# A change to a kernel

A Trainium2 kernel in raw Bass. Each change is traced through the code before it is run; then its result is given, and at the end why.

## The inputs

From the reference program:

~~~python
kernel_name = 'mk_seq_postln_d1_jaxref_r8_3d4cdb'
~~~

The reference program's inputs, by name, type and shape:

~~~text
L0_attn_hidden_states: float32 [4, 256, 512]
L0_attn_qkv_w: float32 [12288, 512]
L0_attn_out_w: float32 [512, 4096]
L0_attn_gate_w: float32 [4096, 512]
L0_attn_norm_w: float32 [4096]
L0_ffn_base_W: float32 [512, 512]
L0_ffn_base_b: float32 [512]
L0_ffn_router_W: float32 [15, 512]
L0_ffn_router_b: float32 [15]
L0_ffn_A: float32 [8, 16, 512]
L0_ffn_B: float32 [8, 512, 16]
L0_ffn_expert_map: int32 [15]
~~~

## The kernel

This version passes the check below. Parts that the changes do not touch are left out, as marked.

~~~python
import numpy as np
import concourse.bass as bass
from concourse import mybir
from concourse.alu_op_type import AluOpType as ALU
from contextlib import ExitStack
FP32 = mybir.dt.float32
FP32R = mybir.dt.float32r
I32 = mybir.dt.int32
ACT = mybir.ActivationFunctionType
AX = mybir.AxisListType
P = 128
BATCH, SEQ, HID = 4, 256, 512
TOK = BATCH * SEQ
TT = TOK // P
HEADS, BLOCK = 32, 32
KT = HID // P
HG = 4
GROUPS = HEADS // HG
W = 512
U = 256
# ... lines 21 to 26 stand in the diff
NB = 8
UNIT = {1: 0, 5: 1, 6: 2, 2: 3, 7: 4, 3: 5, 4: 6}
RING = 16
SLOT = {"first_a": 0, "first_b": 4, "qk0": 0, "va": 7, "vb": 14, "oa": 5, "ob": 9, "g01": 13, "qk1": 4, "g23": 11, "qk2": 2, "qk3": 9}
LOADS0 = ["first", "first_a", "first_b", "g01", "qk1", "g23", "qk2", "qk3"]
LOADS = ["qk0", "va", "vb", "oa", "ob", "g01", "qk1", "g23", "qk2", "qk3"]
LAST_GROUP = {"g01": "qk1", "qk1": "qk2", "g23": "qk3", "qk2": "g01", "qk3": "g23"}
STAGED = [0, 3, 5, 7]
TAIL_LOAD = len(LOADS0) + (GROUPS - 1) * len(LOADS)
NLOADS = TAIL_LOAD + 5
TAIL_O, TAIL_BASE = 0, 8
# ... lines 38 to 40 left out
TAIL_BANK = [4, 5, 6, 7, 0, 1, 2, 3]
FFN_BANK = [0, 1, 2, 3, 7, 6, 0, 1]
# ... lines 43 to 57 left out
def build(nc, stream, xt, x, decay, norm_w, base_b, lora_router, router_b, expert_map, ident_in, ones_in, fresh_in, out):
    ctx = ExitStack()
    with ctx:
        def sb(name, shape, dt=FP32):
            return ctx.enter_context(nc.sbuf_tensor(name, shape, dt))
        def sem(name):
            return ctx.enter_context(nc.semaphore(name))
        stage = sb("stage", [P, 2, 8, U])
        wh = sb("wh", [P, RING, U], FP32R)
        wl = sb("wl", [P, RING, U], FP32R)
        xh = sb("xh", [P, 7, TOK], FP32R)
        xl = sb("xl", [P, 7, TOK], FP32R)
        q2 = sb("q2", [P, 2, TOK], FP32R)
        qh, ql = q2[:, 0, :], q2[:, 1, :]
        kh = sb("kh", [P, TOK], FP32R)
        kl = sb("kl", [P, TOK], FP32R)
        v = sb("v", [P, TT, W])
# ... lines 75 to 81 left out
        stg = sb("stg", [P, 4, W])
        first_out, c22_pre, c12_pre, p5s = stg[:, 0, :], stg[:, 1, :], stg[:, 2, :], stg[:, 3, :]
        sfull = sb("sfull", [P, 2, W])
        sq = sb("sq", [P, W])
        bb = sq[:, :]
        sqacc = sb("sqacc", [P, 2, W])
        acc = sb("acc", [P, TT, HID])
# ... lines 89 to 109 left out
        above = sb("above", [P, HG, NROUTE])
        equal = sb("equal", [P, HG, NROUTE])
        taken = sb("taken", [P, HG, NROUTE])
        wsum = sb("wsum", [P, HG, NEXP])
        def flat(ap):
# ... lines 115 to 123 stand in the diff
        quad = acc[:, :, :].rearrange("p t n -> p (t n)").rearrange("p (q n) -> p q n", q=4)
        bch_h = flat(vh[:, :, :])[:, 0:W]
        bch_l = flat(vl[:, :, :])[:, 0:W]
        x8h, x8l = flat(vh[:, :, :]), flat(vl[:, :, :])
        w0h = yh[:, :, :, :].rearrange("p s a n -> p (s a n)").rearrange("p (u n) -> p u n", n=U)
        w0l = yl[:, :, :, :].rearrange("p s a n -> p (s a n)").rearrange("p (u n) -> p u n", n=U)
        ps = ctx.enter_context(nc.psum_tensor("ps", [P, 8, W], FP32))
        B0, B1, B2, B5, S_B = 0, 1, 2, 3, 4
        x_in = [sem(f"x_in{i}") for i in range(8)]
        w_in = [sem(f"w_in{i}") for i in range(2)]
        res_in = [sem(f"res_in{t}") for t in range(TT)]
        zeros_set, x_hi, x_lo, x_sum = sem("zeros_set"), sem("x_hi"), sem("x_lo"), sem("x_sum")
        d_done, d_out = sem("d_done"), sem("d_out")
        t_in = [sem(f"t_in{i}") for i in range(2)]
        t_part, t_sum, t_hi, t_lo = sem("t_part"), sem("t_sum"), sem("t_hi"), sem("t_lo")
        bias_in = sem("bias_in")
        dec_in = [sem(f"dec_in{i}") for i in range(2)]
        const_in, ar_in = sem("const_in"), sem("ar_in")
        stored = [sem(f"stored{t}") for t in range(TT)]
        p_done = {i: sem(f"p{i}_done") for i in range(1, 8)}
        cp01, cp5, cp12 = sem("cp01"), sem("cp5"), sem("cp12")
        c12_added, c22_added = sem("c12_added"), sem("c22_added")
        c11_out, c21_out, c12_out, c22_out = sem("c11_out"), sem("c21_out"), sem("c12_out"), sem("c22_out")
        q0_hi, q1_hi = sem("q0_hi"), sem("q1_hi")
        q0_lo, q1_lo, k0_lo, k1_lo = sem("q0_lo"), sem("q1_lo"), sem("k0_lo"), sem("k1_lo")
        k0_hi, k1_hi = sem("k0_hi"), sem("k1_hi")
        v_hi, v_lo = sem("v_hi"), sem("v_lo")
        s_parts = sem("s_parts")
        sc_done, s_full, s_hi, s_lo = sem("sc_done"), sem("s_full"), sem("s_hi"), sem("s_lo")
        att_done, sq_done, sq_added = sem("att_done"), sem("sq_done"), sem("sq_added")
        att_part, att_full = sem("att_part"), sem("att_full")
        y_done, y_hi, y_lo = sem("y_done"), sem("y_hi"), sem("y_lo")
# ... lines 156 to 161 stand in the diff
        ss_done, meansq_done, rms_done, power_set = sem("ss_done"), sem("meansq_done"), sem("rms_done"), sem("power_set")
        acc_scaled, x_added, last_added, x1_done, var_done = sem("acc_scaled"), sem("x_added"), sem("last_added"), sem("x1_done"), sem("var_done")
        affine_done, ln1_done, bias_added = sem("affine_done"), sem("ln1_done"), sem("bias_added")
        pool_step = sem("pool_step")
        tr_done, tr_hi, tr_lo = sem("tr_done"), sem("tr_hi"), sem("tr_lo")
        hl_done, shifted, exp_done, hw_done = sem("hl_done"), sem("shifted"), sem("exp_done"), sem("hw_done")
        ht_done, ht_hi, ht_lo = sem("ht_done"), sem("ht_hi"), sem("ht_lo")
        ffn_done, ffn_read, out_ready = sem("ffn_done"), sem("ffn_read"), sem("out_ready")
        dve_step = sem("dve_step")
        block = ctx.enter_context(nc.Block())
        def half(i):
            return slice(i * W, i * W + W)
        def tile(t):
            return slice(t * P, t * P + P)
        def att_banks(e, c0, c1):
            return ps[:, S_B + 2 * e:S_B + 2 * e + 2, c0:c1]
        def by_batch(ap):
            return ap.rearrange("p (b n) -> p b n", b=2)
# ... lines 180 to 186 stand in the diff
        def two_tiles(ap):
            return ap.rearrange("p (t n) -> p t n", t=2)
        def pieces(name, u0, u1):
            first = (SLOT[name] + u0) % RING
            n = u1 - u0
# ... lines 192 to 194 left out
        def wait_free(eng, g, name, part):
            n = block_no(g, 0)
            if part == "A":
                if name == "qk0":
                    eng.wait_ge(p_done[4], n - NB + G23 + 1)
                elif name == "va":
                    eng.wait_ge(p_done[4], n - NB + QK2 + 1)
                elif name == "vb":
                    eng.wait_ge(p_done[4], n - NB + QK3 + 1)
                elif name == "oa":
                    eng.wait_ge(p_done[5], n + V1 + 1)
                elif name == "ob":
                    eng.wait_ge(p_done[3], n + V1 + 1)
                elif name == "g01" and g > 0:
                    eng.wait_ge(p_done[4], n + V1 + 1)
                elif name == "qk1":
# ... lines 211 to 214 left out
                elif name == "g23":
                    eng.wait_ge(p_done[1], n + G01 + 1)
                elif name == "qk2":
                    eng.wait_ge(p_done[4], n + G01 + 1)
                elif name == "qk3":
                    eng.wait_ge(p_done[4], n + QK1 + 1)
            else:
                if name == "qk0":
                    eng.wait_ge(p_done[7], n - NB + QK2 + 1)
                elif name == "va":
                    eng.wait_ge(p_done[7], n - NB + QK3 + 1)
                elif name == "vb":
                    eng.wait_ge(p_done[7], n + QK0 + 1)
                elif name == "g01" and g == 0:
                    eng.wait_ge(d_done, 12)
                elif name == "g23":
                    eng.wait_ge(p_done[7], n + G01 + 1)
                elif name == "qk2":
                    eng.wait_ge(p_done[7], n + QK1 + 1)
                elif name == "qk3":
                    eng.wait_ge(p_done[7], n + G23 + 1)
        @block.sync
        def _(sp):
            def block_load(m):
                s = m % 2
                if m >= 2:
                    sp.wait_ge(t_lo, 2 * (m - 2) + 2)
                sp.dma_start(stage[:, s, 0, :], stream[m, :, 0, :]).then_inc(t_in[s], 16)
                sp.dma_start(stage[:, s, 3:8:2, :], stream[m, :, 1:4, :]).then_inc(t_in[s], 16)
            def rows_load(m, n=2):
                s = m % 2
                if m >= 2:
                    sp.wait_ge(t_lo, 2 * (m - 2) + 2)
# ... lines 248 to 299 left out
            sp.dma_start(ar, lora_router).then_inc(ar_in, 16)
# ... lines 301 to 303 left out
            for t in range(TT):
                sp.wait_ge(out_ready, t + 1)
                sp.dma_start(out[tile(t), :], acc[:, t, :]).then_inc(stored[t], 16)
# ... lines 307 to 309 left out
        def _(act):
            def copy(dst, src, **kw):
                return nc.scalar.activation(dst, src, ACT.Copy, **kw)
            def sums_hi(g, name, part):
# ... lines 314 to 318 left out
                for i, (slot, before, n) in enumerate(runs):
                    ins = copy(wh[:, slot:slot + n, :], stage[:, m % 2, u0 + before:u0 + before + n, :])
                    if i == len(runs) - 1:
                        ins.then_inc(t_hi, 1)
            def rows_hi(m, slot, e, head=None):
                act.wait_ge(t_in[m % 2], 32 * ((m + 1) // 2))
                kw = {} if head is None else {"scale": nw[:, head:head + 1]}
                copy(wh[:, slot:slot + 2, :], stage[:, m % 2, 2 * e:2 * e + 2, :], **kw).then_inc(t_hi, 1)
# ... lines 327 to 331 left out
            def u2_copy(n):
# ... lines 333 to 336 left out
                copy(ps[:, B1, :], ps[:, B0, :]).then_inc(cp01, 1)
            def p5_copy(n):
# ... lines 339 to 341 left out
                copy(p5s, ps[:, B5, :]).then_inc(cp5, 1)
            def u3_copy(n):
# ... lines 344 to 348 left out
                copy(ps[:, B2, :], ps[:, B1, :]).then_inc(cp12, 1)
            def silu(dst, src, scale):
                return nc.scalar.activation(dst, src, ACT.Silu, scale=scale)
            def q0_out(n, h):
                act.wait_ge(p_done[2], n + 1)
                act.wait_ge(sc_done, max(2 * h - 1, 0))
                silu(qh[:, half(0)], ps[:, B0, :], -1.0).then_inc(q0_hi, 1)
                act.wait_ge(q1_lo, h)
                silu(first_out, ps[:, B0, :], -1.0).then_inc(c11_out, 1)
            def q1_out(n, h):
                act.wait_ge(p_done[4], n + 1)
                act.wait_ge(sc_done, 2 * h)
                silu(qh[:, half(1)], ps[:, B2, :], -1.0).then_inc(q1_hi, 1)
# ... lines 362 to 416 left out
            def values_hi(h):
# ... lines 418 to 426 left out
                copy(vh[:, :, :], v[:, :, tile(h % HG)]).then_inc(v_hi, 1)
            def scores_hi(h, e):
# ... lines 429 to 431 left out
                copy(sh[:, 2 * e:2 * e + 2, :], sfull[:, :, 0:SC]).then_inc(s_hi, 1)
            def part(h, e):
                act.wait_ge(att_done, 2 * h + e + 1)
                act.wait_ge(sq_added, 2 * h + e)
                copy(by_batch(sq[:, 0:SEQ]), att_banks(e, SEQ, SC)).then_inc(att_part, 1)
# ... lines 437 to 439 left out
            def y_split(g, t):
# ... lines 441 to 443 left out
                copy(yh[:, t % 2, :, :], y[:, :, tile(t)]).then_inc(y_hi, 1)
# ... lines 445 to 469 left out
            def x_piece(dst, i):
                act.wait_ge(x_in[i], 16)
                copy(dst, quad[:, i // 2, half(i % 2)], scale=-1.0).then_inc(x_hi, 1)
            def x_split(i, place):
                act.wait_ge(x_sum, place + 1)
                copy(xh[:, i - 1, :], y[:, place, :]).then_inc(x_hi, 1)
            def first_weights(e):
                act.wait_ge(w_in[e], 16)
                copy(w0h[:, 2 * e:2 * e + 2, :], stage[:, 0, 2 * e:2 * e + 2, :]).then_inc(t_hi, 1)
# ... lines 479 to 481 left out
            def first_group():
# ... lines 483 to 495 left out
                silu(qh[:, half(0)], ps[:, B0, :], -1.0).then_inc(q0_hi, 1)
# ... lines 497 to 503 left out
                silu(qh[:, half(1)], ps[:, B2, :], -1.0).then_inc(q1_hi, 1)
# ... lines 505 to 669 left out
            def gate_out(bank, n, product_, freed, done):
                act.wait_ge(p_done[product_], n + 1)
                act.wait_ge(gate_done, freed)
                tanh(first_out, ps[:, bank, :], -0.5).then_inc(done, 1)
# ... lines 674 to 676 left out
            def y_high(hh, e, gates):
# ... lines 678 to 680 left out
                elif hh == 2:
# ... lines 682 to 684 left out
                copy(yt[hh][0][:, half(e)], y[:, hh, half(e)]).then_inc(yt_hi, 1)
# ... lines 686 to 798 left out
            def lora_weights_hi():
                act.wait_ge(t_in[(TAIL_LOAD + 4) % 2], 32 * ((TAIL_LOAD + 5) // 2))
                act.wait_ge(att_done, 2 * HEADS)
                copy(bch_h, stage[:, (TAIL_LOAD + 4) % 2, 0:2, :].rearrange("p a n -> p (a n)")).then_inc(t_hi, 2)
            def scale_acc(t):
                nc.scalar.activation(acc[:, t, :], acc[:, t, :], ACT.Copy, scale=rms[:, t:t + 1]).then_inc(acc_scaled, 1)
            def variance(n):
# ... lines 806 to 810 left out
                nc.scalar.activation(junk[:, n % TT, :], acc[:, n % TT, :], ACT.Square, scale=HID ** -0.5, bias=centre[:, n:n + 1],
                                     accum_out=var[:, n:n + 1]).then_inc(var_done, 1)
            def normalize(n, done):
                act.wait_ge(affine_done, n + 1)
                nc.scalar.activation(acc[:, n % TT, :], acc[:, n % TT, :], ACT.Identity, scale=rstd[:, n:n + 1],
                                     bias=shift[:, n:n + 1]).then_inc(done, 1)
            def transposed(t):
# ... lines 818 to 823 stand in the diff
            def lora_transposed(f):
                act.wait_ge(ht_done, f + 1)
                nc.scalar.activation(qh[:, half(f)], ps[:, HT_BANK[f], :], ACT.Copy).then_inc(ht_hi, 1)
            act.wait_ge(rms_done, 1)
            act.wait_ge(o_added, (GROUPS - 1) * TT)
            for t in range(3, 6):
# ... lines 830 to 835 left out
            nc.scalar.activation(arh, ar, ACT.Copy).then_inc(ar_hi, 1)
# ... lines 837 to 854 left out
            normalize(5, ln1_done)
            transposed(4)
            normalize(6, ln1_done)
            variance(7)
            normalize(7, ln1_done)
            transposed(5)
# ... lines 861 to 869 stand in the diff
                normalize(TT + t, out_ready)
            for t in range(4, 7):
                variance(TT + t)
            normalize(TT + 4, out_ready)
            variance(TT + 7)
            for t in range(5, TT):
# ... lines 876 to 879 left out
        def _(dve):
            def minus(dst, full, hi):
                return nc.vector.tensor_tensor(dst, full, f32(hi), ALU.subtract)
            def sums_lo(g, name, part):
# ... lines 884 to 887 left out
                for i, (slot, before, n) in enumerate(runs):
                    ins = minus(wl[:, slot:slot + n, :], stage[:, m % 2, u0 + before:u0 + before + n, :],
                                wh[:, slot:slot + n, :])
                    if i == len(runs) - 1:
                        ins.then_inc(t_lo, 1)
            def rows_lo(m, slot, e, head=None):
                dve.wait_ge(t_hi, 2 * m + e + 1)
                full, hi, lo = stage[:, m % 2, 2 * e:2 * e + 2, :], wh[:, slot:slot + 2, :], wl[:, slot:slot + 2, :]
                if head is None:
                    ins = minus(lo, full, hi)
                else:
                    ins = nc.vector.scalar_tensor_tensor(out=lo, in0=full, scalar=nw[:, head:head + 1], in1=f32(hi),
                                                         op0=ALU.mult, op1=ALU.subtract)
                ins.then_inc(t_lo, 1)
# ... lines 902 to 905 left out
            def c22_add(n):
# ... lines 907 to 912 left out
                nc.vector.tensor_tensor(c22_pre, ps[:, B2, :], p5s, ALU.add).then_inc(c22_added, 1)
            def c12_add(n):
# ... lines 915 to 920 left out
                nc.vector.tensor_tensor(c12_pre, ps[:, B1, :], p5s, ALU.add).then_inc(c12_added, 1)
            def q0_low(n, h):
                dve.wait_ge(q0_hi, h + 1)
                dve.wait_ge(c11_out, n + 1)
                minus(ql[:, half(0)], first_out, qh[:, half(0)]).then_inc(q0_lo, 1)
            def q1_low(n, h):
                dve.wait_ge(q1_hi, h + 1)
                dve.wait_ge(c21_out, n + 1)
                minus(ql[:, half(1)], first_out, qh[:, half(1)]).then_inc(q1_lo, 1)
# ... lines 930 to 940 left out
            def mask(h, e):
# ... lines 942 to 946 left out
                part = att_banks(e, SEQ, W).rearrange("p b (a n) -> p b a n", a=2)
                nc.vector.tensor_tensor(sfull[:, :, SEQ:W].rearrange("p b (a n) -> p b a n", a=2), part,
                                        dec[:, h % 2, 0:P].unsqueeze(1).unsqueeze(1).broadcast_to([P, 2, 2, P]), ALU.mult)
                nc.vector.tensor_tensor(sfull[:, :, 0:SEQ], att_banks(e, 0, SEQ),
                                        dec[:, h % 2, :].unsqueeze(1).broadcast_to([P, 2, SEQ]), ALU.mult)\
                    .then_inc(s_parts, 1)
            def mask_sum(h, e):
                dve.wait_ge(s_parts, 2 * h + e + 1)
                nc.vector.tensor_tensor(sfull[:, :, SEQ:SC], sfull[:, :, SEQ:SC], sfull[:, :, SC:W], ALU.add)\
                    .then_inc(s_full, 1)
            def scores_lo(h, e):
                dve.wait_ge(s_hi, 2 * h + e + 1)
                minus(sl[:, 2 * e:2 * e + 2, :], sfull[:, :, 0:SC], sh[:, 2 * e:2 * e + 2, :]).then_inc(s_lo, 1)
            def add_part(h, e):
                dve.wait_ge(att_part, 2 * h + e + 1)
                nc.vector.tensor_tensor(att_banks(e, P, SEQ), att_banks(e, P, SEQ), by_batch(sq[:, 0:SEQ]), ALU.add)\
                    .then_inc(att_full, 1)
            def gated(h, e):
# ... lines 965 to 972 left out
                nc.vector.scalar_tensor_tensor(out=dst, in0=dst, scalar=1.0, in1=att_banks(e, 0, SEQ),
                                               op0=ALU.add, op1=ALU.mult).then_inc(y_done, 1)
# ... lines 975 to 977 left out
            def out_add(g, t):
# ... lines 979 to 983 left out
                nc.vector.tensor_tensor(acc[:, t, :], acc[:, t, :], ps[:, B5 if t % 2 else B0, :], ALU.add)\
# ... lines 985 to 993 left out
            def x_low(i, dst, hi):
                dve.wait_ge(x_hi, i + 1)
                nc.vector.scalar_tensor_tensor(out=dst, in0=quad[:, i // 2, half(i % 2)], scalar=-1.0, in1=f32(hi),
# ... lines 997 to 1005 left out
            def x_sum_low(i, place):
                dve.wait_ge(x_hi, 9 + place)
                minus(xl[:, i - 1, :], y[:, place, :], xh[:, i - 1, :]).then_inc(x_lo, 1)
            def first_weights(e):
                dve.wait_ge(t_hi, e + 1)
                minus(w0l[:, 2 * e:2 * e + 2, :], stage[:, 0, 2 * e:2 * e + 2, :], w0h[:, 2 * e:2 * e + 2, :])\
                    .then_inc(t_lo, 1)
            def first_low(lo, full, hi, hi_done, place, lo_done):
                dve.wait_ge(hi_done, 1)
                dve.wait_ge(d_out, place)
                minus(lo, full, hi).then_inc(lo_done, 1)
            def first_group():
                first_weights(0)
                x_low(0, xl[:, 0, half(0)], xh[:, 0, half(0)])
                x_low(1, xl[:, 0, half(1)], xh[:, 0, half(1)])
                first_weights(1)
                x_low(2, xl[:, 1, half(0)], xh[:, 1, half(0)])
                x_low(3, xl[:, 1, half(1)], xh[:, 1, half(1)])
                x_low(4, x8l[:, half(0)], x8h[:, half(0)])
                x_low(5, x8l[:, half(1)], x8h[:, half(1)])
                x_low(6, xl[:, 3, half(0)], xh[:, 3, half(0)])
                x_low(7, xl[:, 3, half(1)], xh[:, 3, half(1)])
# ... lines 1028 to 1300 left out
            def mean_square():
                dve.wait_ge(ss_done, 1)
                nc.vector.tensor_scalar(meansq[:, :], ps[:, B5, 0:TT], 4.0 / (HEADS * P), 4.0 * EPS, ALU.mult, ALU.add)\
                    .then_inc(meansq_done, 1)
            nc.vector.memset(f32(s2[:, 0, :, :]).rearrange("p b n -> p (b n)")[:, 0:W], 0.0).then_inc(zeros_set, 1)
# ... lines 1306 to 1326 left out
            def first_residual(t):
                if t < DVE_X:
                    dve.wait_ge(last_added, t + 1)
                    dve.wait_ge(res_in[t], 16)
                    nc.vector.scalar_tensor_tensor(out=acc[:, t, :], in0=acc[:, t, :], scalar=rms[:, t:t + 1],
                                                   in1=res[:, t, :], op0=ALU.mult, op1=ALU.add,
                                                   accum_out=total[:, t:t + 1]).then_inc(x1_done, 1)
                else:
                    dve.wait_ge(t_out, t + 1)
                    dve.wait_ge(x_added, t + 1 - DVE_X)
                    nc.vector.scalar_tensor_tensor(out=acc[:, t, :], in0=ps[:, TAIL_BANK[t], :],
                                                   scalar=rms[:, t:t + 1], in1=acc[:, t, :],
                                                   op0=ALU.mult, op1=ALU.add,
                                                   accum_out=total[:, t:t + 1]).then_inc(x1_done, 1)
            def transposed(t):
                dve.wait_ge(tr_hi, t + 1)
                minus(xl[:, 0:KT, tile(t)], ps[:, 4 + t % 2, :].rearrange("p (k n) -> p k n", k=KT),
                      xh[:, 0:KT, tile(t)]).then_inc(tr_lo, 1)
            each = [P, HG, NROUTE]
            def router_logits(f):
                dve.wait_ge(hl_done, f + 1)
                for b in range(2):
                    lg = hl_bank(f, b)[:, :, NEXP * RANK:NEXP * RANK + NROUTE]
                    link(nc.vector.tensor_tensor(prob[:, 2 * b:2 * b + 2, :], lg,
                                                 rb[:, :].unsqueeze(1).broadcast_to([P, 2, NROUTE]), ALU.add))
# ... lines 1352 to 1354 left out
            def router_top(f):
                dve.wait_ge(exp_done, f + 1)
                link(nc.vector.tensor_reduce(red[:, :], prob[:, :, :], AX.X, ALU.add))
# ... lines 1358 to 1362 left out
            def router_weights(f):
# ... lines 1364 to 1366 left out
                link(nc.vector.tensor_reduce(red[:, :], above[:, :, :], AX.X, ALU.add))
                link(nc.vector.tensor_tensor_scan(taken[:, :, :].rearrange("p t n -> p (t n)"), fresh[:, :],
                                                  equal[:, :, :].rearrange("p t n -> p (t n)"), 0.0,
                                                  ALU.mult, ALU.add))
                link(nc.vector.tensor_tensor(taken[:, :, :], taken[:, :, :],
                                             red[:, :].unsqueeze(2).broadcast_to(each), ALU.add))
                link(nc.vector.scalar_tensor_tensor(out=equal[:, :, :], in0=taken[:, :, :], scalar=float(NEXP),
                                                    in1=equal[:, :, :], op0=ALU.is_le, op1=ALU.mult))
                link(nc.vector.tensor_tensor(above[:, :, :], above[:, :, :], equal[:, :, :], ALU.add))
# ... lines 1376 to 1378 left out
                                             prob[:, :, :].unsqueeze(2).broadcast_to([P, HG, NEXP, NROUTE]),
                                             route[:, :, :].unsqueeze(1).broadcast_to([P, HG, NEXP, NROUTE]), ALU.mult))
                link(nc.vector.tensor_reduce(wsum[:, :, :], wexp[:, :, :, :], AX.X, ALU.add))
                for b in range(2):
                    two = slice(2 * b, 2 * b + 2)
                    nc.vector.tensor_tensor(
                        hw[:, two, :].rearrange("p t (e r) -> p t e r", e=NEXP),
                        hl_bank(f, b)[:, :, 0:NEXP * RANK].rearrange("p t (e r) -> p t e r", e=NEXP),
                        wsum[:, two, :].unsqueeze(3).broadcast_to([P, 2, NEXP, RANK]), ALU.mult).then_inc(hw_done, 1)
            def lora_transposed(f):
                dve.wait_ge(ht_hi, f + 1)
                minus(ql[:, half(f)], ps[:, HT_BANK[f], :], qh[:, half(f)]).then_inc(ht_lo, 1)
            def second_residual(t):
                dve.wait_ge(ffn_done, t + 1)
                dve.wait_ge(bias_added, t + 1)
                nc.vector.scalar_tensor_tensor(out=acc[:, t, :], in0=ps[:, FFN_BANK[t], :], scalar=1.0, in1=acc[:, t, :],
                                               op0=ALU.mult, op1=ALU.add, accum_out=total[:, TT + t:TT + t + 1])\
                    .then_inc(ffn_read, 1)
            def second_centre(t):
                n = TT + t
                dve.wait_ge(ffn_read, t + 1)
                nc.vector.tensor_scalar(centre[:, n:n + 1], total[:, n:n + 1], -1.0 / HID ** 1.5, None, ALU.mult)\
                    .then_inc(mean2_done, 1)
            def last_addition(t):
                dve.wait_ge(t_out, t + 1)
                dve.wait_ge(o_added, (GROUPS - 1) * TT)
                nc.vector.tensor_tensor(acc[:, t, :], acc[:, t, :], ps[:, TAIL_BANK[t], :], ALU.add)\
# ... lines 1406 to 1419 left out
            minus(arl, ar, arh).then_inc(ar_lo, 1)
# ... lines 1421 to 1428 left out
            dve.wait_ge(t_hi, 2 * NLOADS)
            minus(bch_l, stage[:, (TAIL_LOAD + 4) % 2, 0:2, :].rearrange("p a n -> p (a n)"), bch_h).then_inc(t_lo, 2)
            transposed(4)
            transposed(5)
            dve.wait_ge(route_set, NEXP)
            router_logits(0)
            transposed(6)
            router_top(0)
            transposed(7)
            router_weights(0)
            router_logits(1)
            lora_transposed(0)
            router_top(1)
            router_weights(1)
            second_residual(0)
            second_residual(1)
            second_centre(0)
            second_centre(1)
            lora_transposed(1)
            second_residual(2)
            second_residual(3)
            second_centre(2)
# ... lines 1451 to 1457 left out
        def _(pool):
# ... lines 1459 to 1463 left out
            def negative_mean(n):
                pool.wait_ge(x1_done, n + 1)
                nc.gpsimd.tensor_scalar(centre[:, n:n + 1], total[:, n:n + 1], -1.0 / HID ** 1.5, None, ALU.mult)\
                    .then_inc(mean_done, 1)
            def affine(n, m=1):
# ... lines 1469 to 1471 left out
                link(nc.gpsimd.tensor_scalar(var[:, tiles], var[:, tiles], EPS, None, ALU.add))
                link(nc.gpsimd.tensor_tensor(rstd[:, tiles], var[:, tiles], half_power[:, 0:m], ALU.pow))
                nc.gpsimd.tensor_tensor(shift[:, tiles], neg_mean[:, tiles], rstd[:, tiles], ALU.mult)                    .then_inc(affine_done, m)
            def add_x(t):
                pool.wait_ge(acc_scaled, t + 1 - DVE_X)
                pool.wait_ge(res_in[t], 16)
                nc.gpsimd.tensor_tensor(acc[:, t, :], acc[:, t, :], res[:, t, :], ALU.add).then_inc(x_added, 1)
            def add_bias(t):
                pool.wait_ge(bias_in, 16)
                pool.wait_ge(tr_done, t + 1)
                nc.gpsimd.tensor_tensor(acc[:, t, :], acc[:, t, :], bb, ALU.add).then_inc(bias_added, 1)
            parts = [0]
            def sums(g, name):
# ... lines 1485 to 1487 left out
                nc.gpsimd.tensor_tensor(stage[:, s, 1:5:3, :], stage[:, s, 0:6:5, :],
                                        stage[:, s, 7:8, :].broadcast_to([P, 2, U]), ALU.add).then_inc(t_part, 1)
                pool.wait_ge(t_part, parts[0] + 1)
                nc.gpsimd.tensor_tensor(stage[:, s, 2, :], stage[:, s, 1, :], stage[:, s, 5, :], ALU.add)\
# ... lines 1492 to 1494 left out
                nc.gpsimd.tensor_tensor(stage[:, s, 6, :], stage[:, s, 2, :], stage[:, s, 3, :], ALU.add)\
# ... lines 1496 to 1499 left out
            def add_squares(h, e):
# ... lines 1501 to 1505 left out
                nc.gpsimd.tensor_tensor(sqacc[:, e, :], sqacc[:, e, :], sq[:, :], ALU.add).then_inc(sq_added, 1)
# ... lines 1507 to 1510 left out
            nc.gpsimd.memset(acc[:, :, :], 0.0).then_inc(acc_zero, 1)
# ... lines 1512 to 1573 left out
        def _(pe):
            def mm3(dst, wt, mv_, start, stop):
                nc.tensor.matmul(dst, wt[0], mv_[0], start=start, stop=False)
                nc.tensor.matmul(dst, wt[0], mv_[1], start=False, stop=False)
                return nc.tensor.matmul(dst, wt[1], mv_[0], start=False, stop=stop)
            def mm3_onto(dst, wt, mv_, start, stop):
                nc.tensor.matmul(dst, wt[0], mv_[0], start=start, stop=False, skip_group_check=True)
                nc.tensor.matmul(dst, wt[0], mv_[1], start=False, stop=False, skip_group_check=True)
                return nc.tensor.matmul(dst, wt[1], mv_[0], start=False, stop=stop, skip_group_check=True)
            def features(i, bank, name, start, stop):
                slot = (SLOT[name] + UNIT[i]) % RING
                for k in range(2):
                    last = mm3_onto(ps[:, bank, :], (wh[:, slot, tile(k)], wl[:, slot, tile(k)]),
                                    (xh[:, i - 1, half(k)], xl[:, i - 1, half(k)]), start and k == 0, stop and k == 1)
                return last
            def values(i, bank, step, start, stop):
                for t in range(2):
                    dst = ps[:, bank, t * U:t * U + U]
                    tok = 2 * step + t
                    for k, name in enumerate(("va", "vb")):
                        slot = (SLOT[name] + UNIT[i]) % RING
                        xs = slice(k * W + tok * P, k * W + tok * P + P)
                        last = mm3_onto(dst, (xh[:, i - 1, xs], xl[:, i - 1, xs]), (wh[:, slot, :], wl[:, slot, :]),
# ... lines 1597 to 1599 left out
            def product(i, bank, n, start=False, stop=False):
                b = place_of(n)
                if b in (V0, V1):
                    last = values(i, bank, b - V0, start, stop)
                else:
                    last = features(i, bank, NAMES[b], start, stop)
                last.then_inc(p_done[i], 1)
            def units_ready(n, part):
                b = place_of(n)
                name = "vb" if b in (V0, V1) else NAMES[b]
                pe.wait_ge(t_lo, 2 * load_no(group_of(n), name) + (1 if part == "A" else 2))
# ... lines 1611 to 1660 left out
            def attention(h, e):
                pe.wait_ge(v_lo, h + 1)
                pe.wait_ge(s_lo, 2 * h + e + 1)
                for b in (2 * e, 2 * e + 1):
                    bank = ps[:, S_B + b, :]
# ... lines 1666 to 1672 left out
            def output(g):
                n = block_no(g, 0)
                for t in range(TT):
                    bank = B5 if t % 2 else B0
# ... lines 1677 to 1683 left out
                    for hh in range(HG):
                        if t == 0 and hh % 2 == 0:
                            pe.wait_ge(t_lo, 2 * load_no(g, "ob" if hh else "oa") + 2)
# ... lines 1687 to 1690 left out
            def plain(x_lo_first, hi, lo, unit, bank, start, stop, first=False):
                if first:
# ... lines 1693 to 1696 left out
                    pe.wait_ge(t_lo, 1)
# ... lines 1698 to 1709 left out
            def first_value(t):
# ... lines 1711 to 1715 left out
                for k in range(KT):
                    if t == 0:
                        pe.wait_ge(t_lo, 3 + k)
                    hi, lo = quarters[k // 2]
# ... lines 1720 to 1724 left out
            def first_group():
# ... lines 1726 to 1730 left out
                pe.wait_ge(t_lo, 2)
# ... lines 1732 to 1859 left out
            for i in range(WARMUP):
                nc.tensor.matmul(ps[:, 7, :], zero[:, 0:P], zero[:, 0:W], start=True, stop=True)
# ... lines 1862 to 1879 left out
            def tail_output(t, heads):
                bank = TAIL_BANK[t]
                if heads[0] == 0:
                    pe.wait_ge(yt_lo, 2 if t < 4 else 4)
                    pe.wait_ge(t_lo, 2 * TAIL_LOAD + 2)
                    if bank >= S_B:
                        pe.wait_ge(y_done, 2 * HEADS - (bank < S_B + 2))
                    elif bank == B0:
                        pe.wait_ge(c11_out, LAST + 1)
                    elif bank == B1:
                        pe.wait_ge(c12_added, LAST + 1)
                    elif bank == B2:
# ... lines 1892 to 1894 left out
                for hh in heads:
                    if hh == 2:
                        pe.wait_ge(yt_lo, 6 if t < 4 else 8)
                        pe.wait_ge(t_lo, 2 * TAIL_LOAD + 4)
                    row = TAIL_O + 2 * hh
                    last = mm3(ps[:, bank, :], (yt[hh][0][:, tile(t)], yt[hh][1][:, tile(t)]),
                               (wh[:, row:row + 2, :], wl[:, row:row + 2, :]), hh == 0, hh == HG - 1)
# ... lines 1902 to 1910 left out
            def transposed(t):
# ... lines 1912 to 1914 left out
                for k in range(KT):
                    last = nc.tensor.transpose(ps[:, 4 + t % 2, tile(k)], acc[:, t, tile(k)], ident[:, :])
                last.then_inc(tr_done, 1)
            def router_and_lora(f):
                if f:
                    pe.wait_ge(tr_lo, TT)
                else:
                    pe.wait_ge(x1_done, 4)
                pe.wait_ge(ar_lo, 1)
                for q in range(4):
                    t = 4 * f + q
                    pe.wait_ge(tr_lo, t + 1)
                    for k in range(KT):
                        last = mm3(hl_bank(f, q // 2)[:, q % 2, :], (xh[:, k, tile(t)], xl[:, k, tile(t)]),
                                   (arh[:, k, :], arl[:, k, :]), k == 0, k == KT - 1)
                last.then_inc(hl_done, 1)
            def base(t):
                pe.wait_ge(tr_lo, t + 1)
                if t == 0:
                    pe.wait_ge(t_lo, 2 * NLOADS)
                if t < 4:
                    pe.wait_ge(x1_done, t + 5)
                elif t == 4:
                    pe.wait_ge(hw_done, 2)
                elif t == 5:
                    pe.wait_ge(ht_lo, 1)
                else:
# ... lines 1942 to 1954 stand in the diff
            for t in range(3):
                tail_output(t, range(2))
            sum_of_squares()
            tail_output(3, range(2))
            for t in range(4):
# ... lines 1960 to 1980 left out
            pe.wait_ge(ht_lo, 1)
# ... lines 1982 to 1986 left out
            pe.wait_ge(ht_lo, 2)
# ... lines 1988 to 1991 left out
def decay_tables():
    f = np.float32
    base = f(1.0 / 2.0 ** (8.0 / HEADS))
    factor = f(1.0 - 1 / (32 - 1 + 1e-05) + 1e-05)
    slope = (base ** (np.arange(HEADS, dtype=f) + f(1)) * factor).astype(np.float64)
    d = np.arange(SEQ)[None, :] - np.arange(P)[:, None]
    return np.where(d >= 0, np.exp(-slope[:, None, None] * np.maximum(d, 0)), 0.0).astype(f)
def kernel(L0_attn_hidden_states, L0_attn_qkv_w, L0_attn_out_w, L0_attn_gate_w, L0_attn_norm_w, L0_ffn_base_W,
# ... lines 2000 to 2002 left out
    x = np.ascontiguousarray(L0_attn_hidden_states).reshape(TOK, HID)
    qkv = np.asarray(L0_attn_qkv_w).reshape(HEADS, 3, P, KT, P)
    gate = np.asarray(L0_attn_gate_w).reshape(HEADS, P, KT, P)
    wo = np.asarray(L0_attn_out_w).reshape(HID, HEADS, P).transpose(1, 2, 0)
    def halves(w):
        return [w[:, 2 * i:2 * i + 2, :].transpose(2, 1, 0).reshape(P, U) for i in range(2)]
    def paired(w1, w2):
        (b11, b21), (b12, b22) = halves(w1), halves(w2)
        return np.stack([b11, b21, b22, b12], axis=1)
    def value_block(g, k):
        w = qkv[HG * g:HG * g + HG, 2].reshape(2, 2 * P, KT, P)
        b = [[w[j, :, 2 * i + k, :].T for j in range(2)] for i in range(2)]
        return np.stack([b[0][0], b[1][0], b[1][1], b[0][1]], axis=1)
    def rows(a, b):
        return np.concatenate([a.reshape(P, 2, U), b.reshape(P, 2, U)], axis=1)
    blocks = []
    for g in range(GROUPS):
        h = HG * g
        for name in LOADS if g else LOADS0:
            if g == GROUPS - 1 and name in LAST_GROUP:
                name = LAST_GROUP[name]
            if name == "first":
                (q0, q1), (k0, k1) = halves(qkv[h, 0]), halves(qkv[h, 1])
                blocks.append(np.stack([q0, k0, q1, k1], axis=1))
            elif name[:5] == "first":
                w = qkv[h:h + HG, 2].reshape(W, KT, P).transpose(1, 2, 0)
                k = 2 * (name == "first_b")
                blocks.append(rows(w[k], w[k + 1]))
            elif name[:2] == "qk":
                hh = h + int(name[2])
                blocks.append(paired(qkv[hh, 0], qkv[hh, 1]))
            elif name[0] == "g":
                hh = h + int(name[1])
                blocks.append(paired(gate[hh], gate[hh + 1]))
            elif name[0] == "v":
                blocks.append(value_block(g, int(name == "vb")))
            else:
                hh = h - HG + 2 * (name == "ob")
                blocks.append(rows(wo[hh], wo[hh + 1]))
    wb = np.asarray(L0_ffn_base_W).reshape(HID, KT, P).transpose(1, 2, 0)
    wB = np.asarray(L0_ffn_B).transpose(0, 2, 1).reshape(NEXP * RANK, HID)
    blocks.append(rows(wo[HEADS - 4], wo[HEADS - 3]))
    blocks.append(rows(wo[HEADS - 2], wo[HEADS - 1]))
    blocks.append(rows(wb[0], wb[1]))
# ... lines 2047 to 2053 stand in the diff
    fresh = np.ones((HG, NROUTE), np.float32)
    fresh[:, 0] = 0.0
    arrays = {
        "stream": np.stack(blocks), "xt": xt, "x": x, "decay": decay_tables(),
        "norm_w": np.asarray(L0_attn_norm_w).reshape(HEADS, P).T,
        "base_b": np.asarray(L0_ffn_base_b), "lora_router": lora_router, "router_b": np.asarray(L0_ffn_router_b),
        "expert_map": np.asarray(L0_ffn_expert_map),
        "ident_in": np.eye(P, dtype=np.float32), "ones_in": np.ones((P, 2), np.float32), "fresh_in": fresh.reshape(-1),
    }
    arrays = {n: np.ascontiguousarray(a) for n, a in arrays.items()}
# ... lines 2064 to 2070 left out
~~~

## The check

Each version is built for the chip and then run in the instruction-level simulator with its race detector on. The run must end, and the outputs must be finite and agree with the reference within bounds. A version can fail by a data race, a semaphore race, a deadlock, NaN or inf, wrong values, a read of memory that it has not written, or a refusal by the build. The simulator fills memory that was never written with NaN and refuses most reads of bytes that still belong to an earlier tile.

## Change 1, to the kernel above

~~~diff
--- before.py
+++ after.py
@@ -21,6 +21,8 @@
 SC = SEQ + P
 NEXP, NROUTE, RANK = 8, 15, 16
 AR = NEXP * RANK + 16
+AW = 256
+XB = AW - AR
 SCALING = 2.0
 EPS = 1e-5
 QK0, V0, V1, G01, QK1, G23, QK2, QK3 = range(8)
@@ -115,9 +117,9 @@
             return ap.rearrange("p a n -> p (a n)")
         wexp = flat(sfull[:, :, :])[:, 0:HG * NEXP * NROUTE].rearrange("p (t e i) -> p t e i", t=HG, e=NEXP)
         hw = first_out.rearrange("p (t n) -> p t n", t=HG)
-        ar = flat(sfull[:, :, :])[:, 0:KT * AR].rearrange("p (k n) -> p k n", k=KT)
-        arh = xh[:, 6, 0:KT * AR].rearrange("p (k n) -> p k n", k=KT)
-        arl = xl[:, 6, 0:KT * AR].rearrange("p (k n) -> p k n", k=KT)
+        ar = flat(sfull[:, :, :])[:, 0:KT * AW].rearrange("p (k n) -> p k n", k=KT)
+        arh = xh[:, 6, 0:KT * AW].rearrange("p (k n) -> p k n", k=KT)
+        arl = xl[:, 6, 0:KT * AW].rearrange("p (k n) -> p k n", k=KT)
         res = v
         junk = y[:, :, :].rearrange("p a n -> p (a n)").rearrange("p (t n) -> p t n", t=TT)
         yt = ((kh, kl), (qh, ql), (xh[:, 4, :], xl[:, 4, :]), (xh[:, 5, :], xl[:, 5, :]))
@@ -156,6 +158,7 @@
         o_done, o_added, acc_zero, sqacc_zero = sem("o_done"), sem("o_added"), sem("acc_zero"), sem("sqacc_zero")
         mean_done, mean2_done = sem("mean_done"), sem("mean2_done")
         route_set = sem("route_set")
+        columns_done = sem("columns_done")
         gate_done, yt_hi, yt_lo = sem("gate_done"), sem("yt_hi"), sem("yt_lo")
         ar_hi, ar_lo, b_hi, b_lo = sem("ar_hi"), sem("ar_lo"), sem("b_hi"), sem("b_lo")
         t_out = sem("t_out")
@@ -180,7 +183,7 @@
         def f32(ap):
             return ap.bitcast(FP32)
         def hl_bank(f, b):
-            return ps[:, 6 - 2 * f + b, 0:2 * AR].rearrange("p (t n) -> p t n", t=2)
+            return ps[:, 6 - 2 * f + b, :].rearrange("p (t n) -> p t n", t=2)
         def v_part(b, tokens, pair):
             t = 4 * tokens + 2 * (b - V0)
             return v[:, t:t + 2, pair * U:pair * U + U]
@@ -818,6 +821,18 @@
                 act.wait_ge(tr_done, t + 1)
                 nc.scalar.activation(xh[:, 0:KT, tile(t)], ps[:, 4 + t % 2, :].rearrange("p (k n) -> p k n", k=KT),
                                      ACT.Copy).then_inc(tr_hi, 1)
+            def first_columns(t):
+                act.wait_ge(hl_done, t // 4 + 1)
+                if t < 4:
+                    act.wait_ge(x1_done, t + 5)
+                elif t == 4:
+                    act.wait_ge(hw_done, 2)
+                    act.wait_ge(columns_done, 4)
+                elif t == 5:
+                    act.wait_ge(ht_lo, 1)
+                else:
+                    act.wait_ge(ffn_read, t - 5)
+                copy(ps[:, FFN_BANK[t], 0:XB], hl_bank(t // 4, t // 2 % 2)[:, t % 2, AR:AW]).then_inc(columns_done, 1)
             def exponent(f):
                 act.wait_ge(shifted, f + 1)
                 nc.scalar.activation(prob[:, :, :], prob[:, :, :], ACT.Exp).then_inc(exp_done, 1)
@@ -861,9 +876,15 @@
             exponent(0)
             transposed(6)
             transposed(7)
+            for t in range(4):
+                first_columns(t)
             lora_transposed(0)
             exponent(1)
+            first_columns(4)
+            first_columns(5)
             lora_transposed(1)
+            first_columns(6)
+            first_columns(7)
             for t in range(4):
                 variance(TT + t)
             for t in range(4):
@@ -1942,13 +1963,17 @@
                     pe.wait_ge(ffn_read, t - 5)
                 for k in range(KT):
                     row = TAIL_BASE + 2 * k
-                    mm3(ps[:, FFN_BANK[t], :], (xh[:, k, tile(t)], xl[:, k, tile(t)]),
-                        (wh[:, row:row + 2, :], wl[:, row:row + 2, :]), k == 0, False)
+                    wide = [w[:, row:row + 2, :].rearrange("p a n -> p (a n)")[:, XB:W] for w in (wh, wl)]
+                    mm3_onto(ps[:, FFN_BANK[t], XB:W], (xh[:, k, tile(t)], xl[:, k, tile(t)]), wide, k == 0, False)
             def lora(t):
-                mm3(ps[:, FFN_BANK[t], :], (qh[:, tile(t)], ql[:, tile(t)]), (bch_h, bch_l),
-                    False, True).then_inc(ffn_done, 1)
+                if t == 0:
+                    pe.wait_ge(t_lo, 2 * NLOADS)
+                pe.wait_ge(columns_done, t + 1)
+                mm3_onto(ps[:, FFN_BANK[t], :], (qh[:, tile(t)], ql[:, tile(t)]), (bch_h, bch_l),
+                         False, True).then_inc(ffn_done, 1)
             def lora_transposed(f):
                 pe.wait_ge(hw_done, 2 * f + 2)
+                pe.wait_ge(columns_done, 4 if f == 0 else 6)
                 for q in range(4):
                     last = nc.tensor.transpose(ps[:, HT_BANK[f], tile(q)], hw[:, q, :], ident[:, :])
                 last.then_inc(ht_done, 1)
@@ -2047,7 +2072,8 @@
     blocks.append(rows(wb[2], wb[3]))
     blocks.append(rows(wB, np.zeros_like(wB)))
     xt = x.reshape(2, W, 2, 2, P).transpose(0, 2, 4, 3, 1).reshape(4, P, 2 * W)
-    lora_router = np.zeros((P, KT, AR), np.float32)
+    lora_router = np.zeros((P, KT, AW), np.float32)
+    lora_router[:, :, AR:] = wb[:, :, :XB].transpose(1, 0, 2)
     lora_router[:, :, :NEXP * RANK] = np.asarray(L0_ffn_A).reshape(NEXP * RANK, KT, P).transpose(2, 1, 0)
     lora_router[:, :, NEXP * RANK:NEXP * RANK + NROUTE] = \
         np.asarray(L0_ffn_router_W).reshape(NROUTE, KT, P).transpose(2, 1, 0)
~~~

### Trace

1. Hunks in order.
- Constants: `AW = 256`, and `XB = AW - AR` with AR = 8*16+16 = 144, so XB = 112.
- `ar` (in sfull), `arh` and `arl` (xh and xl, index 6) widen from 4*144 = 576 to 4*256 = 1024 elements.
- A new semaphore `columns_done`.
- `hl_bank` spans a full bank, two rows of 256.
- ACT gains `first_columns(t)`, which copies 112 columns PSUM to PSUM, and calls to it for t = 0..7.
- PE `base` writes only columns 112:512 of `FFN_BANK[t]`. `lora` still writes all 512 and gains waits on `t_lo` and `columns_done`. `lora_transposed` gains a `columns_done` wait.
- Host: `lora_router` is [P, KT, 256], with the first 112 columns of `wb` in 144:256.

2. Shapes. sfull is [P, 2, 512], so its flat length is 1024 = KT*AW, and the `ar` view fits exactly. `xh[:, 6, :]` has TOK = 1024 elements, so `arh` and `arl` fit exactly too. On the host `wb` is [KT, P, HID]; `wb[:, :, :XB].transpose(1, 0, 2)` is [P, KT, 112], matching `lora_router[:, :, AR:]`. Columns 128:143 hold the router and column 143 stays zero. No index leaves its buffer.

3. Are the widened bytes free when written? The DMA `sp.dma_start(ar, lora_router)` now fills all of sfull, and `arh` fills the whole of index 6. The waits ahead of the DMA and of `nc.scalar.activation(arh, ar, ACT.Copy)` are left out. The old 576 elements already reached into both sfull rows and past half(0) of index 6. Later `wexp` overwrites sfull only after DVE has issued `minus(arl, ar, arh)`, whose `ar_lo` PE awaits before `router_and_lora`. The printed lines show no new conflict here.

4. The widened product. `router_and_lora` writes `hl_bank(f, q // 2)[:, q % 2, :]`, now 256 columns with rhs `arh[:, k, :]` of 256. For q = 0 that is bank 6 columns 0:256, for q = 1 bank 6 columns 256:512, for q = 3 bank 7 columns 256:512. f = 1 uses banks 4 and 5. The q = 1 start flag clears the bank's written-bits, but the q = 0 group has ended by then and its data stays. Both halves end with right sums, because nothing later accumulates on them.

5. Source and destination of `first_columns`. t = 0: bank 6, 144:256, to bank 0, 0:112. t = 3: bank 7, 400:512, to bank 3. t = 4: bank 4 to bank 7. t = 5: bank 4, second row, to bank 6. t = 6 and 7: bank 5 to banks 0 and 1. The operands are fp32 and ACT may read and write PSUM, so they are legal. `hl_done` at t // 4 + 1 comes from the last matmul of the four tiles, so the source is complete.

6. Destination reuse. For t = 4, bank 7 held the source of t = 2 and 3 and the logits; `hw_done` 2 and `columns_done` 4 cover both. For t = 5, `ht_lo` 1 follows `hw_done` 2 through the transpose. For t = 6, `ffn_read` 1 follows the DVE read of bank 0; t = 7 uses `ffn_read` 2. Each overwrite of old data is covered by one of these waits.

7. Is there a wait cycle? On ACT: columns 0..3, `lora_transposed(0)`, `exponent(1)`, columns 4 and 5, `lora_transposed(1)`, columns 6 and 7.
- Columns 0..3 need x1_done up to 8 and hl_done 1. PE's first transpose needs `columns_done` 4, which ACT reaches beforehand.
- Column 5 needs ht_lo 1, from DVE after `router_logits(1)`, which needs only hl_done 2.
- PE's second transpose needs 6, met before ACT's `lora_transposed(1)`.
- Column 6 needs ffn_read 1, from `second_residual(0)`, which needs PE's `lora(0)`, which needs `columns_done` 1.
The printed orders contain no cycle. Part of the PE call order is left out.

8. `columns_done` is incremented only by ACT copies, one per tile in queue order, and only `wait_ge` reads it. No other increment can satisfy it early.

9. What orders `base(t)` and `first_columns(t)` in one bank? They write disjoint columns: 112:512 by PE and 0:112 by ACT. For t = 6 both wait on `ffn_read` 1, and neither printed function waits on the other. The Trainium skill's PSUM page states that two engines in one bank and quadrant collide even at disjoint columns. The PE call order at lines 1960-1980 is left out, so an overlap is possible but not established on the page. It stays a secondary risk.

10. Does the copied value survive into the sum? Take t = 0, bank 0. `base(0)` issues `mm3_onto(ps[:, FFN_BANK[t], XB:W], ..., wide, k == 0, False)`, so its k = 0 matmul has start=True. The PSUM page of the Trainium skill says such a matmul clears the written-bits of the entire 2 KiB bank on the quadrants it writes, whichever columns it addresses, and then sets only the columns it writes. With 128 output partitions, all four quadrants are involved. After base, bits are set for 112..511 and clear for 0..111.

11. The ACT copy puts base columns into 0:112. The same page says ScalarE writes neither set nor clear the bits. Whether the copy lands before or after `base(0)`, its columns therefore have clear bits once base has run.

12. `lora(0)` then calls `mm3_onto(ps[:, FFN_BANK[t], :], ..., False, True)`. Its first matmul has start=False: at 112..511 it adds, and at 0..111 it finds clear bits and overwrites. The next two add to that. Columns 0:112 end as the LoRA term alone, and the base product x·W for those outputs is lost.

13. Could some other matmul set those bits between base's start and lora? `base` at k = 1..3 writes only 112:512. The transposes and hl matmuls target other banks at that time, by the bank table and the waits of step 6. If `lora(0)` preceded `base(0)`, base's start would wipe its bits and overwrite columns 112:512, losing the LoRA term there, so that order does not help either. The in-kernel copies `ps[:, B0, :]` to `ps[:, B1, :]` differ: there accumulation can rely on bits left set, while here a start in the same bank removes them.

14. The middle and last trips repeat this: t = 4 in bank 7 and t = 7 in bank 1 each have their own start=True in base. All eight tiles lose 112 of 512 columns of the base matmul. `second_residual` reads the bank as finite numbers, and the final normalisation spreads the error over each whole row.

15. Weighing. The overwrite in step 12 is certain on every schedule and gives finite numbers with a large share of the FFN missing. The unordered pair of step 9 is only possible, since the PE order is hidden. Shapes, waits and semaphore counts otherwise hold. The forecast is that the run ends and the output differs from the reference well beyond the bounds.

Verdict before the run: it gives wrong values (chance of passing: 13 in 100).

### Result

The version failed with a data race.

~~~text
PsumBankConflict: PSUM bank conflict (core 0): Activation WRITE(ps) and the earlier PE WRITE(ps) both use PSUM bank 2, partitions 0-31, and nothing orders them: the earlier instruction is PE instruction #5472 and engine Activation is only synchronized with PE instructions through #5460.
Prior Instruction I-13492 :  PE Matmult out=[dt.float32@ps_set+1136:[[4096, 128], [1, 400]]] in=[dt.float32r@wh_set+3696:[[4096, 128], [1, 400]], dt.float32r@xl_set+3328:[[7168, 128], [1, 128]]] start_tensor_calc=False stop_tensor_calc=False tile_size=(128, 128) tile_position=(0, 0) 
Current Instruction I-3366 : ACT Activation wait:S[x1_done]>=7 out=[dt.float32@ps_set+1024:[[4096, 128], [1, 112]]] in=[dt.float32@ps_set+3728:[[4096, 128], [1, 112]], 0, 1, 0] func=ActivationFunctionType.Copy  update:S[columns_done]++1
~~~

## Trying a fix

Step 9's pair, here at `t == 2`: `ps_set+1136` is `base(2)`, matmul #5472; `ps_set+1024` is `first_columns(2)`, synchronized only through #5460. Ordering alone would leave step 12's loss. DVE should add the columns into `acc` instead; `base(4)` must await those reads of bank 7.

~~~diff
--- before.py
+++ after.py
@@ -822,16 +822,4 @@
                 nc.scalar.activation(xh[:, 0:KT, tile(t)], ps[:, 4 + t % 2, :].rearrange("p (k n) -> p k n", k=KT),
                                      ACT.Copy).then_inc(tr_hi, 1)
-            def first_columns(t):
-                act.wait_ge(hl_done, t // 4 + 1)
-                if t < 4:
-                    act.wait_ge(x1_done, t + 5)
-                elif t == 4:
-                    act.wait_ge(hw_done, 2)
-                    act.wait_ge(columns_done, 4)
-                elif t == 5:
-                    act.wait_ge(ht_lo, 1)
-                else:
-                    act.wait_ge(ffn_read, t - 5)
-                copy(ps[:, FFN_BANK[t], 0:XB], hl_bank(t // 4, t // 2 % 2)[:, t % 2, AR:AW]).then_inc(columns_done, 1)
             def exponent(f):
                 act.wait_ge(shifted, f + 1)
@@ -877,13 +865,7 @@
             transposed(6)
             transposed(7)
-            for t in range(4):
-                first_columns(t)
             lora_transposed(0)
             exponent(1)
-            first_columns(4)
-            first_columns(5)
             lora_transposed(1)
-            first_columns(6)
-            first_columns(7)
             for t in range(4):
                 variance(TT + t)
@@ -1410,5 +1392,11 @@
                 dve.wait_ge(ht_hi, f + 1)
                 minus(ql[:, half(f)], ps[:, HT_BANK[f], :], qh[:, half(f)]).then_inc(ht_lo, 1)
+            def first_columns(t):
+                dve.wait_ge(hl_done, t // 4 + 1)
+                dve.wait_ge(bias_added, t + 1)
+                nc.vector.tensor_tensor(acc[:, t, 0:XB], acc[:, t, 0:XB],
+                                        hl_bank(t // 4, t // 2 % 2)[:, t % 2, AR:AW], ALU.add).then_inc(columns_done, 1)
             def second_residual(t):
+                dve.wait_ge(columns_done, t + 1)
                 dve.wait_ge(ffn_done, t + 1)
                 dve.wait_ge(bias_added, t + 1)
@@ -1457,8 +1445,12 @@
             router_top(0)
             transposed(7)
+            for t in range(4):
+                first_columns(t)
             router_weights(0)
             router_logits(1)
             lora_transposed(0)
             router_top(1)
+            for t in range(4, TT):
+                first_columns(t)
             router_weights(1)
             second_residual(0)
@@ -1958,4 +1950,5 @@
                 elif t == 4:
                     pe.wait_ge(hw_done, 2)
+                    pe.wait_ge(columns_done, 4)
                 elif t == 5:
                     pe.wait_ge(ht_lo, 1)
@@ -1974,5 +1967,5 @@
             def lora_transposed(f):
                 pe.wait_ge(hw_done, 2 * f + 2)
-                pe.wait_ge(columns_done, 4 if f == 0 else 6)
+                pe.wait_ge(columns_done, 4 if f == 0 else 8)
                 for q in range(4):
                     last = nc.tensor.transpose(ps[:, HT_BANK[f], tile(q)], hw[:, q, :], ident[:, :])
~~~

Activation no longer writes the `FFN_BANK` banks, so the reported pair is gone. Columns 0:112 take LoRA alone in PSUM, and `acc` supplies their base part before `second_residual`, which awaits `columns_done`. Each DVE read precedes `router_weights(f)`, on which PE already waits. The new risk is `bias_added` reaching 4 and 8 earlier on DVE: Pool's order is hidden, though `add_bias` prints only `bias_in` and `tr_done` waits. A hidden fault of the widened buffers weighs less. Chance of passing: 82 in 100.

The patched version passed the check.

The run confirms that the check passes; the patched version was not run on a chip. The patch cures the fault: DVE adds the columns into `acc`. It gives up ACT's copies, and `router_weights(0)` and `router_weights(1)` can no longer start before `bias_added` reaches 4 and 8. The forecast's claim on the `FFN_BANK` banks is too wide: `copy(ps[:, B1, :], ps[:, B0, :])` still writes bank 1 earlier. By the printed DVE order, `pe.wait_ge(columns_done, t + 1)` in `lora` could go, and so could `base(4)`'s wait for `columns_done` 4: `hw_done` 2 comes from `router_weights(0)`, which stands after those reads in DVE's queue. Neither removal was run.

## Why change 1 failed

The rule comes from the message and the PSUM page: two engines in one bank and quadrant must be ordered, even on disjoint columns. Before the change PE's `base` and `lora` filled the bank alone, in queue order, and DVE read it after `ffn_done`. The changed `pe.wait_ge(columns_done, t + 1)` stands only in `lora`, after `base` has issued.

The chip is at risk too. The PSUM page says such overlapping writes raise `PSUM_COLLISION` and mostly drop the ScalarE write; it measured TensorE against a ScalarE write at disjoint columns on one host only. The harm needs overlap in time (this kernel on a chip: not run).

The trace in hindsight. Step 9 met the right pair and the right collision rule, then left it as "possible but not established on the page" after testing only t = 6. It did not list, tile by tile, that `base` never waits on `columns_done` and that no wait printed in `first_columns(t)` is shown to follow `base(t)` of the same tile. Step 15 then ranked wrong values first, although a conflict stops the run at the access while wrong values are compared only at the end. Its forecast that the run ends is false.

Step 6 checked only ACT's destinations. For t = 4, `base(4)` writes bank 7, and its own waits, `tr_lo` 5 and `hw_done` 2, do not cover ACT's reads of bank 7 for t = 2 and 3. That is a possible second unordered pair (not run): the PE call order, which decides whether a wait for `columns_done` 4 comes earlier in the queue, is left out. No step weighed that ACT's `first_columns(0)` to `first_columns(3)` read banks 6 and 7 while no printed wait orders them against the reads of those banks by DVE's `router_weights(0)`; the PSUM page counts reads against reads as collisions (not run). In the patched version DVE makes both reads, and `base(4)` waits for `columns_done` 4.

The lost base term of steps 10 to 14 never reached a comparison. The patched version keeps the overwrite by `lora` and needs it: banks 0 to 3 hold `tail_output` sums from before, and adding to those in columns 0:112 would give wrong values. Its pass agrees with the overwrite of step 12 in the simulator; the base term of these columns now comes through `acc`.

To carry over. When a second engine starts to read or write a PSUM bank and quadrant that a matmul group fills, look for an order, direct or through other waits, between that access and each of the group's matmuls, tile by tile. A wait placed in front of the group's last product only, or an earlier wait that both sides share, does not order the access against the matmuls issued before that product.
